# A change to a kernel

A Trainium2 kernel in raw Bass. Each change is traced through the code before it is run; then its result is given, and at the end why.

## The inputs

From the reference program:

~~~python
kernel_name = 'mk_gnn_preln_d2_gnn_r64_512ac5'
~~~

The reference program's inputs, by name, type and shape:

~~~text
x: float32 [100000, 128]
src: int32 [25000]
dst: int32 [25000]
edge_attr_128: float32 [25000, 128]
L0_gnn_msg_W1: float32 [384, 128]
L0_gnn_msg_b1: float32 [128]
L0_gnn_msg_W2: float32 [128, 128]
L0_gnn_msg_b2: float32 [128]
L0_gnn_upd_W1: float32 [256, 128]
L0_gnn_upd_b1: float32 [128]
L0_gnn_upd_W2: float32 [128, 128]
L0_gnn_upd_b2: float32 [128]
L0_gnn_ln_gamma: float32 [128]
L0_gnn_ln_beta: float32 [128]
L1_gnn_u: float32 [64, 128]
L1_gnn_W1a: float32 [256, 256]
L1_gnn_b1a: float32 [256]
L1_gnn_W1b: float32 [256, 128]
L1_gnn_b1b: float32 [128]
L1_gnn_W2a: float32 [384, 256]
L1_gnn_b2a: float32 [256]
L1_gnn_W2b: float32 [256, 128]
L1_gnn_b2b: float32 [128]
~~~

## The kernel

This version passes the check below. Parts that the changes do not touch are left out, as marked.

~~~python
from contextlib import ExitStack
import concourse.bass as bass
from concourse import mybir
F32 = mybir.dt.float32
BF16 = mybir.dt.bfloat16
I32 = mybir.dt.int32
ALU = mybir.AluOpType
ACT = mybir.ActivationFunctionType
P = 128
TILES = 4
GROUP = TILES * P
LN_EPS = 1e-5
NO_ROW = 1 << 20
class At:
    def __init__(self, turn, slot, per):
        self.turn, self.slot, self.per = turn, slot, per
    @staticmethod
    def number(i, per):
        return At(i // per, i % per, per)
    def __add__(self, lag):
        return At(self.turn + (self.slot + lag) // self.per, (self.slot + lag) % self.per, self.per)
    @property
    def index(self):
        return self.turn * self.per + self.slot
    @property
    def done(self):
        return self.turn * self.per + (self.slot + 1)
    def ring(self, n):
        return self.slot % n
    def uses(self, n, each=1):
        return self.turn * (self.per // n * each) + (self.slot // n + 1) * each
    def inside(self, groups):
        return not isinstance(self.turn, int) or 0 <= self.index < groups
    def quarter(self):
        return self.slot % 4, At(self.turn, self.slot // 4, self.per // 4)
def steps(eng, body, first, end, loop_turns, per):
    a, b = loop_turns
    if b > a:
        for i in range(first, a * per):
            body(At.number(i, per))
        with eng.Fori(a, b) as turn:
            for slot in range(per):
                body(At(turn, slot, per))
    for i in range(b * per if b > a else first, end):
        body(At.number(i, per))
def ring_landed(g, n, dmas=1):
    return g.uses(n, 16 * dmas)
def build(nc, x, edge_attr_T, src_cols, dst_cols, next_cols, dst_rows, prev_rows,
          bias_columns, bias_rows_f, free_rows, msg_W1, msg_W2, upd_W1, upd_W2, W1a, W1b, W2a, W2b, out):
    n_nodes, D = x.shape
    NG = -(-n_nodes // GROUP)
    EG = src_cols.shape[0]
    n_edges = EG * GROUP
    assert D == P and NG > 12 and EG >= 8
    x1_table = nc.dram_tensor("x1_scratch", [n_nodes + n_edges, D], F32, kind="Internal").ap()
    x1, x1_edge = x1_table[0:n_nodes, :], x1_table[n_nodes:n_nodes + n_edges, :]
    MAP_COLS = -(-n_nodes // P)
    row_map = nc.dram_tensor("row_map_scratch", [P * MAP_COLS, 1], I32, kind="Internal").ap()
    edge_row_d = nc.dram_tensor("edge_row_scratch", [EG, P, TILES], I32, kind="Internal").ap()
    src_row_d = nc.dram_tensor("src_row_scratch", [EG, P, TILES], I32, kind="Internal").ap()
    same_d = nc.dram_tensor("same_scratch", [EG, GROUP], F32, kind="Internal").ap()
    rcount_d = nc.dram_tensor("rcount_scratch", [EG, GROUP], F32, kind="Internal").ap()
    counts_d = nc.dram_tensor("counts_scratch", [2, EG, GROUP], BF16, kind="Internal").ap()
    rowidx_d = nc.dram_tensor("rowidx_scratch", [EG, P, TILES], I32, kind="Internal").ap()
    carry_d = nc.dram_tensor("carry_scratch", [3, EG + 1], F32, kind="Internal").ap()
    ctx = ExitStack()
    with ctx:
        def sb(name, shape, dt=F32):
            return ctx.enter_context(nc.sbuf_tensor(name, shape, dt))
        def sem(name):
            return ctx.enter_context(nc.semaphore(name))
        def sems(prefix, names):
            return {n: sem(f"{prefix}_{n}") for n in names.split()}
        def slot_sems(name, n):
            return [sem(f"{name}{k}") for k in range(n)]
# ... lines 76 to 113 left out
        def take(n):
            n_taken[0] += n
            return room[n_taken[0] - n:n_taken[0]]
# ... lines 117 to 126 left out
        a_mT, a_sum, a_uT = take(1), take(2), take(1)
        a_t, a_that, a_scaled, a_new, a_same = take(1), take(1), take(1), take(1), take(1)
        n_taken[0] = 0
        b_xs, b_xd, b_xb, b_new = take(4), take(4), take(4), take(4)
# ... lines 131 to 139 left out
        class Norms:
            def __init__(self, name):
                def two(what, *shape):
                    return [sb(f"{name}_{what}{k}", [P, 12, *shape]) for k in range(2)]
                self.stats = two("stats", 6)
                self.both, self.diff, self.sq = two("both"), two("diff"), two("sq")
                self.mean, self.sumsq, self.sd, self.rstd, self.shift = (
                    two("mean"), two("sumsq"), two("sd"), two("rstd"), two("shift"))
        node_norms, edge_norms = Norms("nn"), Norms("en")
        bank = [ctx.enter_context(nc.psum_tensor(f"bank{k}", big, F32)) for k in range(8)]
        hT_ps, v0_ps, v1_ps, o_ps, d_ps = bank[0:5]
# ... lines 151 to 154 left out
        L = sems("lists", "idx idx_out count ends_out ends_in carry carry_out carry_in rcount rcount_out")
        W = sems("folded", "pe dve rows_in")
        N = sems("n", "stats link var sd norms xn hT_ps hT u_ps uT d_ps t that scaled xb x1 "
                      "x1n h1T_ps h1T v0_ps v1_ps v0T v1T o_ps out")
        n_x_in, n_x1_stored, n_out_stored = slot_sems("n_x_in", 4), slot_sems("n_x1_stored", 8), slot_sems("n_out_stored", 2)
        A = sems("a", "stats t_stats link var sd norms xsn xdn s_ps d_ps sT dT m_ps mT sum u_ps uT o_ps xb t that scaled new")
# ... lines 161 to 166 left out
        B = sems("b", "stats link var sd norms xsn xdn s_ps d_ps sT dT m_ps mT z_ps zT sum agg u_ps uT o_ps xb new")
        b_src_in, b_scattered, b_outidx_in = (slot_sems(f"b_{w}", 4) for w in ("src_in", "scattered", "outidx_in"))
        b_idx_in, b_xd_in, b_attr_in, b_same_in = (slot_sems(f"b_{w}_in", n) for w, n in (("idx", 4), ("xd", 4), ("attr", 2), ("same", 2)))
        N_WEIGHT_DMAS = 9
        N_COL_DMAS = 2
        MAP_TURNS = -(-EG // 4)
        A_STEPS = (-8, max(NG + 9, 4 * (EG + 2), 8 * MAP_TURNS + 2 * (EG + 1)))
        A_LOOP = (2, min((NG - 4) // 8, (EG - 2) // 2))
        SET_STEPS, SET_LOOP = (0, 8 * MAP_TURNS), (2, min(A_LOOP[1], (EG - 1) // 4))
        GET_STEPS, GET_LOOP = (8 * MAP_TURNS, A_STEPS[1]), (MAP_TURNS + 1, min(A_LOOP[1], MAP_TURNS + (EG - 1) // 4))
        B_STEPS, B_LOOP = (-4, EG + 3), (1, (EG - 4) // 4)
        def all_landed(eng, slots, groups, dmas=1):
            for k, s in enumerate(slots):
                eng.wait_ge(s, 16 * dmas * len(range(k, groups, len(slots))))
        def first_phase_done(eng):
            eng.wait_ge(N["out"], NG)
            eng.wait_ge(A["new"], EG)
            all_landed(eng, n_x1_stored, NG)
            all_landed(eng, n_out_stored, NG)
            all_landed(eng, a_stored, EG)
        def wait_all(eng, pairs):
            for _, count_ in pairs:
                if not isinstance(count_, int):
                    eng.lower_val(count_)
            eng.wait_ge(ident_ready, 2)
            for semaphore, count_ in pairs:
                eng.wait_ge(semaphore, count_)
        NO_LOOP = (0, 0)
        def map_group(i):
            return At(i.turn, i.slot // 2, 4)
        def last_group(g):
            return isinstance(g.turn, int) and g.index == NG - 1
        def node_rows(t, g):
            rows = t[n_nodes - GROUP:n_nodes, :] if last_group(g) else t[bass.ds(g.index * GROUP, GROUP), :]
            return rows.rearrange("(p j) f -> p (j f)", p=P)
        def edge_rows(t, g):
            return t[bass.ds(g.index * GROUP, GROUP), :].rearrange("(j p) f -> p j f", p=P)
        def tiles(t):
            return t[:, :].rearrange("p (j f) -> p j f", j=TILES)
        def tile(t, j):
            return t[:, j * P:(j + 1) * P]
        def list_row(t, g):
            return t[bass.ds(g.index, 1), :].broadcast_to([P, GROUP])
        def idx_cols(t, g):
            return t[bass.ds(g.index, 1), :, :].rearrange("o p j -> (o p) j")
        block = ctx.enter_context(nc.Block())
        @block.sync
        def _(sp):
            def list_loads():
                sp.dma_start(cols[:, :], bias_columns).then_inc(bias_cols_in, 16)
                sp.dma_start(bias_f[:, :, :], bias_rows_f.rearrange("(o b) f -> o b f", o=1)).then_inc(bias_cols_in, 16)
                sp.dma_start(dstc[:, :, :], dst_cols.rearrange("g p j -> p g j")).then_inc(edge_lists_in, 16)
                sp.dma_start(nextc[:, :, :], next_cols.rearrange("g p j -> p g j")).then_inc(edge_lists_in, 16)
                sp.dma_start(dstr, dst_rows).then_inc(edge_lists_in, 16)
                sp.dma_start(prevr, prev_rows).then_inc(edge_lists_in, 16)
# ... lines 222 to 232 left out
                    sp.dma_start(edge_row_d.rearrange("g p j -> p g j"), edge_row[:, :, :]).then_inc(L["idx_out"], 16)
                    sp.wait_ge(L["idx_out"], 48)
                    sp.wait_ge(L["count"], 2)
                    sp.dma_start(carry_d[0:1, 0:EG].rearrange("o g -> g o"), count[:, GROUP - 1:GROUP]).then_inc(L["ends_out"], 16)
                    sp.dma_start(carry_d[1:2, 0:EG].rearrange("o g -> g o"), through[:, GROUP - 1:GROUP]).then_inc(L["ends_out"], 16)
                    sp.wait_ge(L["ends_out"], 32)
                    sp.dma_start(ends[:, 0, :], carry_d[0:1, 0:EG]).then_inc(L["ends_in"], 16)
                    sp.dma_start(ends[:, 1, :], carry_d[1:2, 0:EG]).then_inc(L["ends_in"], 16)
                if i == 2:
                    sp.wait_ge(L["carry"], 2)
                    sp.dma_start(carry_d[2:3, :], carries[:, :]).then_inc(L["carry_out"], 16)
                    sp.wait_ge(L["carry_out"], 16)
                    sp.dma_start(carry_in[:, :], carry_d[2:3, 0:EG].rearrange("o g -> g o")).then_inc(L["carry_in"], 16)
                    sp.wait_ge(W["dve"], 8)
                    for k in range(6):
                        sp.dma_start(msg_upd_rows[k:k + 1, :], msg_upd_parts[:, k % 3, :]).then_inc(W["rows_in"], 16)
                if i == 4:
                    sp.wait_ge(L["rcount"], 3)
                    sp.dma_start(counts_d[0], counts_hi).then_inc(L["idx_out"], 16)
                    sp.dma_start(counts_d[1], counts_lo).then_inc(L["idx_out"], 16)
                    sp.wait_ge(L["idx_out"], 80)
                if i == 6:
                    sp.wait_ge(L["rcount"], 5)
                    sp.dma_start(rcount_d, rcount).then_inc(L["rcount_out"], 16)
            def step(i):
                g = i + 3
                if g.inside(NG):
                    if (g + -4).inside(NG):
                        sp.wait_ge(N["xb"], (g + -4).done)
                        sp.wait_ge(N["xn"], (g + -4).done)
                    sp.dma_start(n_x[g.ring(4)][:, :], node_rows(x, g)).then_inc(n_x_in[g.ring(4)], 16)
                if isinstance(i.turn, int):
                    list_stores(i.index)
                q, e = i.quarter()
                f = e + 2
                if q == 0 and f.inside(EG):
                    r = f.ring(2)
                    if (f + -2).inside(EG):
                        sp.wait_ge(a_xs_in[r], ring_landed(f + -2, 2, TILES))
                        sp.wait_ge(a_xd_in[r], ring_landed(f + -2, 2, TILES))
                    sp.dma_start(srcidx[r][:, :], idx_cols(src_cols, f)).then_inc(a_idx_in[r], 16)
                    sp.dma_start(dstidx[r][:, :], idx_cols(dst_cols, f)).then_inc(a_idx_in[r], 16)
                f = e
                if q == 1 and f.inside(EG):
                    if (f + -1).inside(EG):
                        sp.wait_ge(A["sum"], (f + -1).done)
                    sp.dma_start(a_same[0][:, :], list_row(same_d, f)).then_inc(a_same_in[0], 16)
                f = e + -1
                if q == 0 and f.inside(EG):
                    if (f + -1).inside(EG):
                        wait_all(sp, [(A["u_ps"], (f + -1).done)])
                    for part in range(2):
                        sp.dma_start(a_counts[3 * part:3 * part + 3, :],
                                     counts_d[part][bass.ds(f.index, 1), :].broadcast_to([3, GROUP])).then_inc(a_counts_in, 16)
                f = e + -2
                if q == 2 and f.inside(EG):
                    sp.wait_ge(A["new"], f.done)
                    sp.dma_start(edge_rows(x1_edge, f), tiles(a_new[0])).then_inc(a_stored[0], 16)
                f = e + 1
                if q == 3 and f.inside(EG):
                    r = f.ring(2)
                    if (f + -2).inside(EG):
                        sp.wait_ge(A["m_ps"], (f + -2).done)
                    sp.dma_start(a_attrT[r][:, :], edge_attr_T[:, bass.ds(f.index * GROUP, GROUP)]).then_inc(a_attr_in[r], 16)
                g = i + -3
                if g.inside(NG):
                    sp.wait_ge(N["x1"], g.done)
                    if last_group(g):
                        p = g + -1
                        sp.wait_ge(n_x1_stored[p.ring(8)], ring_landed(p, 8))
                    sp.dma_start(node_rows(x1, g), n_x1[g.ring(8)][:, :]).then_inc(n_x1_stored[g.ring(8)], 16)
                g = i + -8
                if g.inside(NG):
                    sp.wait_ge(N["out"], g.done)
                    if last_group(g):
                        p = g + -1
                        sp.wait_ge(n_out_stored[p.ring(2)], ring_landed(p, 2))
                    sp.dma_start(node_rows(out, g), n_out[g.ring(2)][:, :]).then_inc(n_out_stored[g.ring(2)], 16)
            def map_set_loads(m):
                r = m.ring(2)
                if (m + -2).inside(EG):
                    wait_all(sp, [(map_set[r], ring_landed(m + -2, 2, TILES))])
                sp.dma_start(map_idx[r][:, :], idx_cols(rowidx_d, m)).then_inc(map_set_in[r], 16)
                sp.dma_start(map_rows[r][:, :], idx_cols(edge_row_d, m)).then_inc(map_set_in[r], 16)
            def map_set_step(i):
                step(i)
                m = map_group(i)
                if isinstance(m.turn, int) and m.index == 0 and i.slot == 0:
                    map_set_loads(m)
                if i.slot % 2 == 0 and (m + 1).inside(EG):
                    map_set_loads(m + 1)
            def map_get_step(i):
                step(i)
                m = map_group(i) + (1 - 4 * MAP_TURNS)
                if i.slot % 2 == 0 and m.inside(EG):
                    r = m.ring(2)
                    if (m + -2).inside(EG):
                        wait_all(sp, [(map_got[r], ring_landed(m + -2, 2, TILES))])
                    sp.dma_start(map_idx[r][:, :], idx_cols(src_cols, m)).then_inc(map_get_in[r], 16)
                m = map_group(i) + (-1 - 4 * MAP_TURNS)
                if i.slot % 2 == 0 and m.inside(EG):
                    r = m.ring(2)
                    wait_all(sp, [(map_got[r], ring_landed(m, 2, TILES))])
                    sp.dma_start(idx_cols(src_row_d, m), map_rows[r][:, :]).then_inc(map_stored[r], 16)
            steps(sp, step, A_STEPS[0], -2, NO_LOOP, 8)
            list_loads()
            steps(sp, step, -2, SET_STEPS[0], NO_LOOP, 8)
            steps(sp, map_set_step, *SET_STEPS, SET_LOOP, 8)
            all_landed(sp, map_set, EG, TILES)
            sp.dma_start(map_idx[0][:, :], idx_cols(src_cols, At.number(0, 4))).then_inc(map_get_in[0], 16)
            steps(sp, map_get_step, *GET_STEPS, GET_LOOP, 8)
# ... lines 344 to 380 left out
        def _(pe):
            def transpose4(ps, src):
                for j in range(TILES):
                    last = pe.transpose(tile(ps, j), tile(src, j), ident[:, :])
                return last
            def product(ps, weights, h, parts):
                for k, (row, part) in enumerate(parts):
                    last = pe.matmul(ps[:, :], weights[:, row, h * P:(h + 1) * P], part[:, :],
                                     start=(k == 0), stop=(k == len(parts) - 1))
                return last
            def rows_product(ps, bias, parts, weights):
                if bias is not None:
                    pe.matmul(ps[:, :], ones3[:, :], bias_rows[:, bias, :], start=True, stop=False)
                for j in range(TILES):
                    for h, part in enumerate(parts):
                        last_of = h == len(parts) - 1
                        last = pe.matmul(tile(ps, j), tile(part, j), weights[:, h, :], start=(bias is None and h == 0),
                                         stop=(last_of and (bias is None or j == TILES - 1)))
                return last
# ... lines 400 to 478 left out
            pe.wait_ge(b2a_ready, 1)
            steps(pe, step, 0, 1, NO_LOOP, 8)
            pe.wait_ge(W["dve"], 1)
            pe.matmul(bank[7][:, 2 * P:3 * P], msg_W2T[:, :], upd_W1s[:, 1, :], start=True, stop=True)
            pe.matmul(bank[7][0:1, 3 * P:4 * P], cols[:, MSG_B2:MSG_B2 + 1], upd_W1s[:, 1, :], start=True, stop=True
                      ).then_inc(W["pe"], 1)
            steps(pe, step, 1, A_STEPS[1], A_LOOP, 8)
            def edge_step(i):
                ta_ps, tb_ps, z_ps, d_ps = bank[0:4]
                m_ps, u_ps = bank[4:6], bank[6:8]
                g = i
                if g.inside(EG):
                    r = g.ring(2)
                    pe.wait_ge(B["sT"], g.done)
                    pe.wait_ge(b_attr_in[r], ring_landed(g, 2))
                    product(m_ps[0], W1as, 0, [(0, b_sT[r]), (1, b_attrT[r])])
                    product(m_ps[1], W1as, 1, [(0, b_sT[r]), (1, b_attrT[r])]).then_inc(B["m_ps"], 1)
                g = i + -1
                if g.inside(EG):
                    r = g.ring(2)
                    pe.wait_ge(B["dT"], g.done)
                    pe.wait_ge(B["agg"], g.done)
                    product(u_ps[0], W2as, 0, [(0, b_dT[r]), (1, b_agg[r])])
                    product(u_ps[1], W2as, 1, [(0, b_dT[r]), (1, b_agg[r])]).then_inc(B["u_ps"], 1)
                g = i
                if g.inside(EG):
                    r = g.ring(2)
                    pe.wait_ge(B["mT"], g.done)
                    product(z_ps, W1bs, 0, [(0, b_mT[0][r]), (1, b_mT[1][r])]).then_inc(B["z_ps"], 1)
                g = i + 1
                if g.inside(EG):
                    r = g.ring(2)
                    pe.wait_ge(B["xsn"], g.done)
                    transpose4(ta_ps, b_xsn[r]).then_inc(B["s_ps"], 1)
                    pe.wait_ge(B["xdn"], g.done)
                    transpose4(tb_ps, b_xdn[r]).then_inc(B["d_ps"], 1)
                g = i + -1
                if g.inside(EG):
                    r = g.ring(2)
                    if (g + -1).inside(EG):
                        pe.wait_ge(B["new"], (g + -1).done)
                    pe.wait_ge(B["uT"], g.done)
                    rows_product(d_ps, None, [b_uT[0][r], b_uT[1][r]], W2bs).then_inc(B["o_ps"], 1)
            first_phase_done(pe)
            steps(pe, edge_step, *B_STEPS, B_LOOP, 4)
        @block.scalar
        def _(act):
            def relu(out_, in_, bias=None):
                if bias is None:
                    return act.activation(out_[:, :], in_[:, :], ACT.Relu)
                return act.activation(out_[:, :], in_[:, :], ACT.Relu, bias=bias)
            def col(k):
                return cols[:, k:k + 1]
            def root(norms, r):
                return act.activation(norms.sd[r][:, :], norms.sumsq[r][:, :], ACT.Sqrt, bias=eps[:, :], scale=1.0 / D)
            def norm(norms, r, stream, dst, src):
                for j in range(TILES):
                    c = stream * TILES + j
                    last = act.activation(tile(dst, j), tile(src, j), ACT.Identity,
                                          bias=norms.shift[r][:, c:c + 1], scale=norms.rstd[r][:, c:c + 1])
                return last
            act.dma_start(free_b[:, :, :], free_rows.rearrange("(o k) f -> o k f", o=1).broadcast_to([P, 3, P])
                          ).then_inc(weights_in, 16)
            for dst, src in ((upd_W1s, upd_W1), (upd_W2s, upd_W2), (W2as, W2a), (W2bs, W2b),
                             (msg_W1s, msg_W1), (msg_W2s, msg_W2), (W1as, W1a), (W1bs, W1b)):
                act.dma_start(dst[:, :, :], src.rearrange("(k p) n -> p k n", p=P)).then_inc(weights_in, 16)
            act.wait_ge(const_ready, 5)
            def step(i):
                q, e = i.quarter()
                g = i + -6
                if g.inside(NG):
                    act.wait_ge(N["v0_ps"], g.done)
                    relu(n_v0T[g.ring(2)], v0_ps, b2a_full[:, 0:1]).then_inc(N["v0T"], 1)
                    act.wait_ge(N["v1_ps"], g.done)
                    relu(n_v1T[g.ring(2)], v1_ps, b2a_full[:, 1:2]).then_inc(N["v1T"], 1)
                f = e + -1
                if q == 1 and f.inside(EG):
                    act.wait_ge(A["u_ps"], f.done)
                    relu(a_uT[0], a_ps[2], col(UPD_B1)).then_inc(A["uT"], 1)
                g = i + -5
                if g.inside(NG):
                    act.wait_ge(N["h1T_ps"], g.done)
                    relu(n_h1T[g.ring(2)], hT_ps).then_inc(N["h1T"], 1)
                g = i
                if g.inside(NG):
                    act.wait_ge(N["u_ps"], g.done)
                    relu(n_uT[g.ring(2)], v0_ps, col(UPD_B1)).then_inc(N["uT"], 1)
                b = i + 1
                if b.inside(NG + 5):
                    act.wait_ge(N["norms"], b.done)
                g = i + -2
                if g.inside(NG):
                    if (g + -2).inside(NG):
                        act.wait_ge(N["scaled"], (g + -2).done)
                    norm(node_norms, b.ring(2), 1, n_that[g.ring(2)], n_t[g.ring(2)]).then_inc(N["that"], 1)
                g = i + -4
                if g.inside(NG):
                    if (g + -2).inside(NG):
                        act.wait_ge(N["h1T_ps"], (g + -2).done)
                    norm(node_norms, b.ring(2), 2, n_x1n[g.ring(2)], n_x1[g.ring(8)]).then_inc(N["x1n"], 1)
                b = i + 2
                if b.inside(NG + 5):
                    act.wait_ge(N["var"], b.done)
                    root(node_norms, b.ring(2)).then_inc(N["sd"], 1)
                g = i + 1
                if g.inside(NG):
                    act.wait_ge(N["hT_ps"], g.done)
                    relu(n_hT[g.ring(2)], hT_ps).then_inc(N["hT"], 1)
                f = e
                if q == 2 and f.inside(EG):
                    act.wait_ge(A["m_ps"], f.done)
                    if (f + -1).inside(EG):
                        act.wait_ge(A["sum"], (f + -1).done)
                    relu(a_mT[0], a_ps[0], col(MSG_B1)).then_inc(A["mT"], 1)
                f = e + -2
                if q == 0 and f.inside(EG):
                    act.wait_ge(A["norms"], e.done)
                    if (f + -1).inside(EG):
                        act.wait_ge(A["scaled"], (f + -1).done)
                    norm(edge_norms, e.ring(2), 2, a_that[0], a_t[0]).then_inc(A["that"], 1)
                b = e + 1
                if q == 3 and b.inside(EG + 2):
                    act.wait_ge(A["var"], b.done)
                    root(edge_norms, b.ring(2)).then_inc(A["sd"], 1)
                f = e
                if q == 1 and f.inside(EG):
                    act.wait_ge(A["s_ps"], f.done)
                    relu(a_sT[0], a_ps[0]).then_inc(A["sT"], 1)
                    act.wait_ge(A["d_ps"], f.done)
                    relu(a_dT[f.ring(2)], a_ps[1]).then_inc(A["dT"], 1)
            steps(act, step, A_STEPS[0], 0, NO_LOOP, 8)
            act.wait_ge(bias_cols_in, 16 * N_COL_DMAS)
            act.wait_ge(b2a_ready, 1)
            steps(act, step, 0, A_STEPS[1], A_LOOP, 8)
            def edge_step(i):
                ta_ps, tb_ps, z_ps, d_ps = bank[0:4]
                m_ps, u_ps = bank[4:6], bank[6:8]
                g = i
                if g.inside(EG):
                    r = g.ring(2)
                    act.wait_ge(B["m_ps"], g.done)
                    relu(b_mT[0][r], m_ps[0], col(B1A))
                    relu(b_mT[1][r], m_ps[1], col(B1A + 1)).then_inc(B["mT"], 1)
                g = i + -1
                if g.inside(EG):
                    r = g.ring(2)
                    act.wait_ge(B["u_ps"], g.done)
                    relu(b_uT[0][r], u_ps[0], b2a_full[:, 0:1])
                    relu(b_uT[1][r], u_ps[1], b2a_full[:, 1:2]).then_inc(B["uT"], 1)
                g = i
                if g.inside(EG):
                    r = g.ring(2)
                    act.wait_ge(B["z_ps"], g.done)
                    if (g + -2).inside(EG):
                        act.wait_ge(B["sum"], (g + -2).done)
                    act.activation(b_zT[r][:, :], z_ps[:, :], ACT.Identity, bias=col(B1B)).then_inc(B["zT"], 1)
                g = i + 2
                if g.inside(EG):
                    act.wait_ge(B["var"], g.done)
                    root(edge_norms, g.ring(2)).then_inc(B["sd"], 1)
                g = i + 1
                if g.inside(EG):
                    r = g.ring(2)
                    act.wait_ge(B["s_ps"], g.done)
                    relu(b_sT[r], ta_ps).then_inc(B["sT"], 1)
                    act.wait_ge(B["d_ps"], g.done)
                    relu(b_dT[r], tb_ps).then_inc(B["dT"], 1)
            first_phase_done(act)
            steps(act, edge_step, *B_STEPS, B_LOOP, 4)
        @block.vector
        def _(dve):
            def stats(norms, r, stream, src):
                for j in range(TILES):
                    last = dve.bn_stats(norms.stats[r][:, stream * TILES + j, :], tile(src, j))
                return last
            def variances(norms, r, link, n):
                s = norms.stats[r]
                dve.tensor_tensor(norms.diff[r][:, :], s[:, :, 1], s[:, :, 4], ALU.subtract).then_inc(link, 1)
                dve.tensor_tensor(norms.both[r][:, :], s[:, :, 2], s[:, :, 5], ALU.add)
                dve.wait_ge(link, 3 * n - 2)
                dve.scalar_tensor_tensor(out=norms.sq[r][:, :], in0=norms.diff[r][:, :], scalar=D / 4.0,
                                         in1=norms.diff[r][:, :], op0=ALU.mult, op1=ALU.mult).then_inc(link, 1)
                dve.scalar_tensor_tensor(out=norms.mean[r][:, :], in0=norms.diff[r][:, :], scalar=-0.5, in1=s[:, :, 1],
                                         op0=ALU.mult, op1=ALU.add)
                dve.wait_ge(link, 3 * n - 1)
                return dve.tensor_tensor(norms.sumsq[r][:, :], norms.sq[r][:, :], norms.both[r][:, :], ALU.add)
            def invert(norms, r, link, n):
                dve.reciprocal(norms.rstd[r][:, :], norms.sd[r][:, :]).then_inc(link, 1)
                dve.wait_ge(link, 3 * n)
                return dve.scalar_tensor_tensor(out=norms.shift[r][:, :], in0=norms.mean[r][:, :], scalar=-1.0,
                                                in1=norms.rstd[r][:, :], op0=ALU.mult, op1=ALU.mult)
            def norm(norms, r, stream, dst, src):
                for j in range(TILES):
                    c = stream * TILES + j
                    last = dve.tensor_scalar(tile(dst, j), tile(src, j), norms.mean[r][:, c:c + 1],
                                             norms.rstd[r][:, c:c + 1], ALU.subtract, ALU.mult)
                return last
            for norms in (node_norms, edge_norms):
                for r in range(2):
                    dve.memset(norms.stats[r][:, :, :], 0.0).then_inc(const_ready, 1)
# ... lines 679 to 712 left out
            def step(i):
# ... lines 714 to 719 left out
                if g.inside(NG):
                    norm(node_norms, b.ring(2), 0, n_xn[g.ring(4)], n_x[g.ring(4)]).then_inc(N["xn"], 1)
                if q == 0 and e.inside(EG + 2):
                    dve.wait_ge(A["sd"], e.done)
                    invert(edge_norms, e.ring(2), A["link"], e.done).then_inc(A["norms"], 1)
                if q == 1 and e.inside(EG):
                    if (e + -1).inside(EG):
                        dve.wait_ge(A["s_ps"], (e + -1).done)
                    norm(edge_norms, e.ring(2), 0, a_xsn[0], a_xs[e.ring(2)]).then_inc(A["xsn"], 1)
                    norm(edge_norms, e.ring(2), 1, a_xdn[e.ring(2)], a_xd[e.ring(2)]).then_inc(A["xdn"], 1)
                g = i + -7
                if g.inside(NG):
                    dve.wait_ge(N["o_ps"], g.done)
                    if (g + -2).inside(NG):
                        dve.wait_ge(n_out_stored[g.ring(2)], ring_landed(g + -2, 2))
                    dve.tensor_tensor(n_out[g.ring(2)][:, :], o_ps[:, :], n_x1[g.ring(8)][:, :], ALU.add
                                      ).then_inc(N["out"], 1)
                g = i + -1
                if g.inside(NG):
                    dve.wait_ge(N["d_ps"], g.done)
                    if (g + -2).inside(NG):
                        dve.wait_ge(N["that"], (g + -2).done)
                    dve.scalar_tensor_tensor(out=n_t[g.ring(2)][:, :], in0=n_xn[g.ring(4)][:, :], scalar=0.0,
                                             in1=d_ps[:, :], op0=ALU.max, op1=ALU.add).then_inc(N["t"], 1)
                f = e + -1
                if q == 0 and f.inside(EG):
                    dve.wait_ge(a_same_in[0], ring_landed(f, 1))
                    dve.wait_ge(A["mT"], f.done)
                    before = 0.0
                    if (f + -1).inside(EG):
                        dve.wait_ge(A["sum"], (f + -1).done)
                        before = a_sum[(f + -1).ring(2)][:, GROUP - 1:GROUP]
                    dve.tensor_tensor_scan(a_sum[f.ring(2)][:, :], a_same[0][:, :], a_mT[0][:, :], before,
                                           ALU.mult, ALU.add).then_inc(A["sum"], 1)
                b = i + 2
                r = b.ring(2)
                g, last = b, None
                if g.inside(NG):
                    dve.wait_ge(n_x_in[g.ring(4)], ring_landed(g, 4))
                    last = stats(node_norms, r, 0, n_x[g.ring(4)])
                g = i + -3
                if g.inside(NG):
                    dve.wait_ge(N["x1"], g.done)
                    last = stats(node_norms, r, 2, n_x1[g.ring(8)])
                g = i + -1
                if g.inside(NG):
                    dve.wait_ge(N["t"], g.done)
                    last = stats(node_norms, r, 1, n_t[g.ring(2)])
                if b.inside(NG + 5):
                    last.then_inc(N["stats"], 1)
                    dve.wait_ge(N["stats"], b.done)
                    variances(node_norms, r, N["link"], b.done).then_inc(N["var"], 1)
                eb = e + 1
                if q == 2 and eb.inside(EG):
                    dve.wait_ge(a_xs_in[eb.ring(2)], ring_landed(eb, 2, TILES))
                    stats(edge_norms, eb.ring(2), 0, a_xs[eb.ring(2)])
                    dve.wait_ge(a_xd_in[eb.ring(2)], ring_landed(eb, 2, TILES))
                    stats(edge_norms, eb.ring(2), 1, a_xd[eb.ring(2)]).then_inc(A["stats"], 1)
                f = e + -1
                if q == 3 and f.inside(EG):
                    dve.wait_ge(A["o_ps"], f.done)
                    dve.scalar_tensor_tensor(out=a_t[0][:, :], in0=a_xdn[f.ring(2)][:, :], scalar=0.0,
                                             in1=a_ps[2][:, :], op0=ALU.max, op1=ALU.add).then_inc(A["t"], 1)
                if q == 3 and eb.inside(EG + 2):
                    if f.inside(EG):
                        dve.wait_ge(A["t"], f.done)
                        stats(edge_norms, eb.ring(2), 2, a_t[0]).then_inc(A["t_stats"], 1)
                        dve.wait_ge(A["t_stats"], f.done)
                    if eb.inside(EG):
                        dve.wait_ge(A["stats"], eb.done)
                    variances(edge_norms, eb.ring(2), A["link"], eb.done).then_inc(A["var"], 1)
                g = i
                if g.inside(NG):
                    if (g + -4).inside(NG):
                        dve.wait_ge(N["x1"], (g + -4).done)
                    dve.tensor_tensor(tiles(n_xb[g.ring(4)]), tiles(n_x[g.ring(4)]), beta_b.unsqueeze(1).broadcast_to([P, TILES, P]),
                                      ALU.add).then_inc(N["xb"], 1)
                if isinstance(i.turn, int):
                    edge_counts(i.index)
            steps(dve, step, A_STEPS[0], -2, NO_LOOP, 8)
            dve.wait_ge(bias_cols_in, 16 * N_COL_DMAS)
            def wide(k):
                return bias_parts[:, k, :, :].rearrange("o b (j f) -> o b j f", j=TILES)
            rests = [bias_f[:, :, :], bias_rest[:, 0, :, :], bias_rest[:, 1, :, :]]
            n = 0
            for k in range(3):
                for b in range(2):
                    dve.tensor_copy(wide(k)[:, b, :, :],
                                    rests[k][:, b, :].unsqueeze(1).broadcast_to([1, TILES, P])).then_inc(bias_chain, 1)
                n += 2
                dve.wait_ge(bias_chain, n)
                if k < 2:
                    dve.tensor_tensor(rests[k + 1], rests[k], wide(k)[:, :, 0, :], ALU.subtract).then_inc(bias_chain, 1)
                    n += 1
                    dve.wait_ge(bias_chain, n)
            steps(dve, step, -2, 0, NO_LOOP, 8)
            dve.wait_ge(W["pe"], 1)
            dve.tensor_tensor(b2a_full[:, :], bank[7][:, 0:2], cols[:, B2A:B2A + 2], ALU.add).then_inc(b2a_ready, 1)
            dve.wait_ge(edge_lists_in, 64)
            dve.tensor_tensor(samec[:, :, :], dstc[:, :, :], nextc[:, :, :], ALU.is_equal).then_inc(L["idx"], 1)
            dve.wait_ge(L["idx"], 1)
            dve.scalar_tensor_tensor(out=rowidx[:, :, :], in0=samec[:, :, :], scalar=float(NO_ROW), in1=dstc[:, :, :],
                                     op0=ALU.mult, op1=ALU.add).then_inc(L["idx"], 1)
            dve.tensor_tensor(samer, dstr, prevr, ALU.is_equal).then_inc(L["idx"], 1)
            dve.wait_ge(L["idx"], 3)
            dve.tensor_tensor_scan(count, samer, ones_r, 0.0, ALU.mult, ALU.add).then_inc(L["count"], 1)
            dve.tensor_tensor_scan(through, samer, zeros_r, 1.0, ALU.mult, ALU.add).then_inc(L["count"], 1)
            dve.tensor_copy(msg_W2T[:, :], bank[7][:, P:2 * P]).then_inc(W["dve"], 1)
            dve.wait_ge(weights_in, 16 * N_WEIGHT_DMAS)
            steps(dve, step, 0, A_STEPS[1], A_LOOP, 8)
            def edge_step(i):
                d_ps = bank[3]
                g = i + -1
                if g.inside(EG):
                    r = g.ring(2)
                    dve.wait_ge(b_same_in[r], ring_landed(g, 2, 2))
                    dve.wait_ge(B["zT"], g.done)
# ... lines 837 to 845 left out
                if g.inside(EG):
                    dve.wait_ge(B["sd"], g.done)
                    r = g.ring(2)
                    invert(edge_norms, r, B["link"], g.done).then_inc(B["norms"], 1)
                    norm(edge_norms, r, 0, b_xsn[r], b_xs[g.ring(4)]).then_inc(B["xsn"], 1)
                    norm(edge_norms, r, 1, b_xdn[r], b_xd[g.ring(4)]).then_inc(B["xdn"], 1)
                g = i + 2
                if g.inside(EG):
                    r = g.ring(2)
                    dve.wait_ge(b_src_in[g.ring(4)], ring_landed(g, 4, TILES))
                    stats(edge_norms, r, 0, b_xs[g.ring(4)])
                    dve.wait_ge(b_xd_in[g.ring(4)], ring_landed(g, 4))
                    stats(edge_norms, r, 1, b_xd[g.ring(4)]).then_inc(B["stats"], 1)
                    dve.wait_ge(B["stats"], g.done)
                    variances(edge_norms, r, B["link"], g.done).then_inc(B["var"], 1)
                g = i + -2
                if g.inside(EG):
# ... lines 863 to 871 left out
        def _(pool):
            pool.memset(ident[:, :], 0.0).then_inc(ident_ready, 1)
            pool.wait_ge(ident_ready, 1)
            pool.affine_select(out=ident[:, :], in_=ident[:, :], compare_op=ALU.not_equal, fill=1.0, base=0,
                               pattern=[[-1, P]], channel_multiplier=1).then_inc(ident_ready, 1)
            pool.iota(own_row[:, :], pattern=[[1, MAP_COLS]], base=0, channel_multiplier=MAP_COLS).then_inc(ident_ready, 1)
            pool.iota(edge_row[:, :, :], pattern=[[GROUP, EG], [P, TILES]], base=n_nodes, channel_multiplier=1
                      ).then_inc(ident_ready, 1)
            def over_tiles(dst, src, row, op):
                return pool.tensor_tensor(tiles(dst), tiles(src), row.unsqueeze(1).broadcast_to([P, TILES, P]), op)
            def gather(dst, table, idx, j, semaphore):
                pool.indirect_dma_start(out=tile(dst, j), out_offset=None, in_=table,
                                        in_offset=bass.IndirectOffsetOnAxis(ap=idx[:, j:j + 1], axis=0)
                                        ).then_inc(semaphore, 16)
            def scatter(table, idx, src, semaphore):
                for j in range(TILES):
                    pool.indirect_dma_start(out=table, in_=tile(src, j), in_offset=None,
                                            out_offset=bass.IndirectOffsetOnAxis(ap=idx[:, j:j + 1], axis=0),
                                            bounds_check=n_nodes - 1, oob_is_err=False).then_inc(semaphore, 16)
            def step(i):
                q, e = i.quarter()
                g = i + -2
                if g.inside(NG):
                    s = g.ring(2)
                    pool.wait_ge(N["that"], g.done)
                    over_tiles(n_scaled[s], n_that[s], gamma_b, ALU.mult).then_inc(N["scaled"], 1)
                    pool.wait_ge(N["scaled"], g.done)
                    if (g + -8).inside(NG):
                        pool.wait_ge(N["out"], (g + -8).done)
                        pool.wait_ge(n_x1_stored[g.ring(8)], ring_landed(g + -8, 8))
                    pool.wait_ge(N["xb"], g.done)
                    pool.tensor_tensor(n_x1[g.ring(8)][:, :], n_scaled[s][:, :], n_xb[g.ring(4)][:, :], ALU.add
                                       ).then_inc(N["x1"], 1)
                f = e + 2 if q else e + 1
                r = f.ring(2)
                if f.inside(EG):
                    first = q in (1, 3)
                    if first:
                        waits = [(a_idx_in[r], ring_landed(f, 2, 2))]
                        if (f + -2).inside(EG):
                            waits.append((A["xsn" if q == 1 else "xdn"], (f + -2).done))
                            if q == 3:
                                waits.append((A["xb"], (f + -2).done))
                        wait_all(pool, waits)
                    for j in ((0, 1) if first else (2, 3)):
                        if q in (1, 2):
                            gather(a_xs[r], x, srcidx[r], j, a_xs_in[r])
                        else:
                            gather(a_xd[r], x, dstidx[r], j, a_xd_in[r])
                if q == 2 and e.inside(EG):
                    pool.wait_ge(a_xd_in[e.ring(2)], ring_landed(e, 2, TILES))
                    if (e + -2).inside(EG):
                        pool.wait_ge(A["new"], (e + -2).done)
                    over_tiles(a_xb[e.ring(2)], a_xd[e.ring(2)], beta_b, ALU.add).then_inc(A["xb"], 1)
                f = e + -2
                if q == 1 and f.inside(EG):
                    pool.wait_ge(A["that"], f.done)
                    if (f + -1).inside(EG):
                        pool.wait_ge(A["new"], (f + -1).done)
                    over_tiles(a_scaled[0], a_that[0], gamma_b, ALU.mult).then_inc(A["scaled"], 1)
                    pool.wait_ge(A["scaled"], f.done)
                    if (f + -1).inside(EG):
                        pool.wait_ge(a_stored[0], ring_landed(f + -1, 1))
                    pool.tensor_tensor(a_new[0][:, :], a_scaled[0][:, :], a_xb[f.ring(2)][:, :], ALU.add
                                       ).then_inc(A["new"], 1)
            def map_set_step(i):
                m = map_group(i)
                r, half = m.ring(2), i.slot % 2
                if m.inside(EG):
                    if half == 0:
                        wait_all(pool, [(map_set_in[r], ring_landed(m, 2, 2))])
                    for j in (2 * half, 2 * half + 1):
                        pool.indirect_dma_start(out=row_map, in_=map_rows[r][:, j:j + 1], in_offset=None,
                                                out_offset=bass.IndirectOffsetOnAxis(ap=map_idx[r][:, j:j + 1], axis=0),
                                                bounds_check=n_nodes - 1, oob_is_err=False).then_inc(map_set[r], 16)
                step(i)
            def map_get_step(i):
                m = map_group(i) + -4 * MAP_TURNS
                r, half = m.ring(2), i.slot % 2
                if m.inside(EG):
                    if half == 0:
                        waits = [(map_get_in[r], ring_landed(m, 2))]
                        if (m + -2).inside(EG):
                            waits.append((map_stored[r], ring_landed(m + -2, 2)))
                        wait_all(pool, waits)
                    for j in (2 * half, 2 * half + 1):
                        pool.indirect_dma_start(out=map_rows[r][:, j:j + 1], out_offset=None, in_=row_map,
                                                in_offset=bass.IndirectOffsetOnAxis(ap=map_idx[r][:, j:j + 1], axis=0)
                                                ).then_inc(map_got[r], 16)
                step(i)
            steps(pool, step, A_STEPS[0], 0, NO_LOOP, 8)
            pool.wait_ge(weights_in, 16 * N_WEIGHT_DMAS)
            pool.wait_ge(map_own_in, 16)
            steps(pool, map_set_step, *SET_STEPS, SET_LOOP, 8)
            all_landed(pool, map_set, EG, TILES)
            steps(pool, map_get_step, *GET_STEPS, GET_LOOP, 8)
            first_phase_done(pool)
            def edge_step(i):
                g = i + 3
                if g.inside(EG):
                    r = g.ring(4)
                    waits = [(b_idx_in[r], ring_landed(g, 4))]
                    if (g + -4).inside(EG):
                        waits.append((B["xsn"], (g + -4).done))
                    wait_all(pool, waits)
                    for j in range(TILES):
                        gather(b_xs[r], x1_table, srcidx[r], j, b_src_in[r])
                g = i + 1
                if g.inside(EG):
                    r = g.ring(4)
                    pool.wait_ge(b_xd_in[r], ring_landed(g, 4))
# ... lines 983 to 991 left out
def kernel(**inputs):
# ... lines 993 to 995 left out
    a = {k: np.ascontiguousarray(v) for k, v in inputs.items()}
    n_edges = a["src"].shape[0]
    groups = -(-n_edges // GROUP)
    pad = groups * GROUP - n_edges
    def padded(v, fill):
        return np.concatenate([v, np.full((pad,) + v.shape[1:], fill, v.dtype)])
    def columns(v):
        return np.ascontiguousarray(v.reshape(groups, TILES, P).transpose(0, 2, 1))
    dst, none = a["dst"], np.full(1, -1, a["dst"].dtype)
    arrays = {
        "x": a["x"],
        "edge_attr_T": np.ascontiguousarray(padded(a["edge_attr_128"], 0).T),
        "src_cols": columns(padded(a["src"], 0)),
        "dst_cols": columns(padded(dst, 0)),
        "next_cols": columns(padded(np.concatenate([dst[1:], none]), 0)),
        "dst_rows": padded(dst, -1).reshape(groups, GROUP),
        "prev_rows": padded(np.concatenate([none, dst[:-1]]), -2).reshape(groups, GROUP),
    }
    columns_of = [a["L0_gnn_msg_b1"], a["L0_gnn_msg_b2"], a["L0_gnn_upd_b1"], a["L1_gnn_b1a"], a["L1_gnn_b1b"],
# ... lines 1015 to 1023 left out
    aps = {k: nc.dram_tensor(k, v.shape, mybir.dt.from_np(v.dtype), kind="ExternalInput").ap() for k, v in arrays.items()}
    out = nc.dram_tensor("out", a["x"].shape, F32, kind="ExternalOutput").ap()
# ... lines 1026 to 1029 left out
~~~

## The check

Each version is built for the chip and then run in the instruction-level simulator with its race detector on. The run must end, and the outputs must be finite and agree with the reference within bounds. A version can fail by a data race, a semaphore race, a deadlock, NaN or inf, wrong values, a read of memory that it has not written, or a refusal by the build. The simulator fills memory that was never written with NaN and refuses most reads of bytes that still belong to an earlier tile.

## Change 1, to the kernel above

~~~diff
--- before.py
+++ after.py
@@ -285,7 +285,7 @@
                         sp.dma_start(a_counts[3 * part:3 * part + 3, :],
                                      counts_d[part][bass.ds(f.index, 1), :].broadcast_to([3, GROUP])).then_inc(a_counts_in, 16)
                 f = e + -2
-                if q == 2 and f.inside(EG):
+                if q == 3 and f.inside(EG):
                     sp.wait_ge(A["new"], f.done)
                     sp.dma_start(edge_rows(x1_edge, f), tiles(a_new[0])).then_inc(a_stored[0], 16)
                 f = e + 1
@@ -531,8 +531,8 @@
                 return cols[:, k:k + 1]
             def root(norms, r):
                 return act.activation(norms.sd[r][:, :], norms.sumsq[r][:, :], ACT.Sqrt, bias=eps[:, :], scale=1.0 / D)
-            def norm(norms, r, stream, dst, src):
-                for j in range(TILES):
+            def norm(norms, r, stream, dst, src, which=range(TILES)):
+                for j in which:
                     c = stream * TILES + j
                     last = act.activation(tile(dst, j), tile(src, j), ACT.Identity,
                                           bias=norms.shift[r][:, c:c + 1], scale=norms.rstd[r][:, c:c + 1])
@@ -591,11 +591,13 @@
                         act.wait_ge(A["sum"], (f + -1).done)
                     relu(a_mT[0], a_ps[0], col(MSG_B1)).then_inc(A["mT"], 1)
                 f = e + -2
-                if q == 0 and f.inside(EG):
+                if q == 1 and f.inside(EG):
                     act.wait_ge(A["norms"], e.done)
                     if (f + -1).inside(EG):
                         act.wait_ge(A["scaled"], (f + -1).done)
-                    norm(edge_norms, e.ring(2), 2, a_that[0], a_t[0]).then_inc(A["that"], 1)
+                    norm(edge_norms, e.ring(2), 2, a_that[0], a_t[0], (0, 1))
+                if q == 1 and f.inside(EG):
+                    norm(edge_norms, e.ring(2), 2, a_that[0], a_t[0], (2, 3)).then_inc(A["that"], 1)
                 b = e + 1
                 if q == 3 and b.inside(EG + 2):
                     act.wait_ge(A["var"], b.done)
@@ -924,7 +926,7 @@
                         pool.wait_ge(A["new"], (e + -2).done)
                     over_tiles(a_xb[e.ring(2)], a_xd[e.ring(2)], beta_b, ALU.add).then_inc(A["xb"], 1)
                 f = e + -2
-                if q == 1 and f.inside(EG):
+                if q == 2 and f.inside(EG):
                     pool.wait_ge(A["that"], f.done)
                     if (f + -1).inside(EG):
                         pool.wait_ge(A["new"], (f + -1).done)
~~~

### Trace

1. The hunks, in order.
 - Sync `step`: the store of `a_new[0]` into `x1_edge` (waits `A["new"]`, increments `a_stored[0]`) goes from q 2 to q 3.
 - Scalar `norm`: new argument `which`, default `range(TILES)`.
 - Scalar `step`: the norm of `a_t[0]` into `a_that[0]` goes from q 0 to q 1 and is split into tiles (0, 1) and (2, 3). Only the second half increments `A["that"]`.
 - Pool `step`: the block for `f = e + -2` that makes `a_scaled[0]` and `a_new[0]` (increments `A["scaled"]`, `A["new"]`) goes from q 1 to q 2.

2. `which`. Columns are `c = stream * TILES + j`, so stream 2 gives 8, 9, then 10, 11. All four tiles of `a_that[0]` are written, with one increment per group as before. The other callers pass five arguments and keep all four tiles. Operands are the same SBUF tensors. This closes.

3. Scalar norm at q 1. It reads `norms.shift` and `rstd` at `e.ring(2)`, which the Vector queue inverts at q 0 of e; `act.wait_ge(A["norms"], e.done)` covers that. They are next inverted at e+2, after `A["sd"]`, whose `root` comes later on the Scalar queue than this norm. The ring is safe.

4. Could `a_t[0]` be overwritten before this later read? The Vector queue writes group e-1 at q 3 of e, behind `A["o_ps"]`. The relu into `a_uT[0]` for e-1 now comes before the norm in the q 1 step, so that path no longer covers the norm by itself. At i = 11 (e = 2, q 3), the node block has g = 10 and waits `N["that"]` for group 8, which the Scalar queue produces in step 10, after the norm of step 9. With the strict FIFO the Trainium skill gives ScalarE, that covers the read while node groups last. After NG is exhausted, the cover may depend on left-out lines, the PE `step` among them; this stays open for the tail.

5. Pool block at q 2. For e = 2, f = 0: it waits `A["that"]` >= 1, made by Scalar at i = 9, and `(f + -1)` is outside, so there are no more edge waits. Its own inputs are available. What else stands in Pool's q 2 step? Before it is the block
 `if q == 2 and e.inside(EG):` with `if (e + -2).inside(EG): pool.wait_ge(A["new"], (e + -2).done)`.
 This guards the overwrite of `a_xb[e.ring(2)]`.

6. Run it by hand, i = 4e + q.
 - i = 2 (e = 0): (e-2) is outside, no wait; `A["xb"]` becomes 1. The new block has f = -2 and does nothing.
 - i = 6 (e = 1): (e-2) = -1, no wait; `A["xb"]` becomes 2. f = -1, nothing.
 - i = 10 (e = 2): (e-2) = 0 is inside EG (EG >= 8). Pool waits `A["new"]` >= `At(0).done` = 1.
 
 Who has incremented `A["new"]` by then? The printed producer is the Pool line `pool.tensor_tensor(a_new[0]...).then_inc(A["new"], 1)` for f = e-2. In the earlier version group 0 was made at i = 9. Now it is made at i = 10, below the wait, on the same queue. `A["new"]` is 0, so Pool cannot pass its own wait.

7. Can another engine raise `A["new"]`? Sync only waits on it, and `first_phase_done` only waits. The omitted regions of Pool's queue are in `edge_step`, reached after this. The arithmetic of `At` does not alter the result: i = 10 is turn 1, slot 2; `quarter()` gives q = 2 and e = At(0, 2, ...) or its equal with index 2, because per becomes 2 and turn 1, slot 0 has index 2. `e + -2` gives turn 0, slot 0, done 1. The step is before the dynamic loop, which begins at turn 2, and `map_set_step` calls `step(i)` for it.

8. Sync store at q 3. For e = 2 at i = 11 it waits `A["new"]` >= 1 and then stores; it also blocks for ever. Its reuse guard, `a_stored[0]` on Pool for f-1, is in the right order: Sync q 3 of e-1 precedes Pool q 2 of e. No separate fault there.

9. Weighing. The self-wait at Pool's i = 10 is met on every schedule: one in-order queue waits for an increment placed after the wait. Work on the other queues drains up to their dependence on Pool, then nothing advances. The possible `a_t[0]` race lies only in a late tail that is never reached, and at i = 11 node semaphores order it. The forecast is a deadlock in the first phase, with Pool stopped on `A["new"]`.

Verdict before the run: it deadlocks (chance of passing: 2 in 100).

### Result

The version deadlocked.

~~~text
DeadlockException: Deadlock detected!
simulate(): machine quiescent with 16 timeline(s) still parked — deadlock:
  core 0 I-207: parked on SemWait { wait: SyncWait { sync_type: semaphore, id: 182, ant_name: Some("a_new"), wait_mode: sem_ge_imm, wait_value: Some(1), wait_reg: None }, receive_overhead_ns: 0 }
  core 0 I-2093: parked on SemWait { wait: SyncWait { sync_type: semaphore, id: 145, ant_name: Some("n_out"), wait_mode: sem_ge_imm, wait_value: Some(6), wait_reg: None }, receive_overhead_ns: 12 }
  core 0 I-4130: parked on SemWait { wait: SyncWait { sync_type: semaphore, id: 123, ant_name: Some("n_var"), wait_mode: sem_ge_imm, wait_value: Some(15), wait_reg: None }, receive_overhead_ns: 8 }
  core 0 I-5821: parked on SemWait { wait: SyncWait { sync_type: semaphore, id: 159, ant_name: Some("n_out_stored1"), wait_mode: sem_ge_imm, wait_value: Some(32), wait_reg: None }, receive_overhead_ns: 7 }
[cut]
~~~

## Trying a fix

Step 6 found it: `I-207`, wanting `a_new` >= 1, fits Pool's `A["new"]` self-wait at i = 10 or Sync's starved store at i = 11; the message is cut. Producing before refilling `a_xb` cures it; a Vector wait settles step 4's open tail.

~~~diff
--- before.py
+++ after.py
@@ -781,4 +781,6 @@
                 if q == 3 and f.inside(EG):
                     dve.wait_ge(A["o_ps"], f.done)
+                    if (f + -1).inside(EG):
+                        dve.wait_ge(A["that"], (f + -1).done)
                     dve.scalar_tensor_tensor(out=a_t[0][:, :], in0=a_xdn[f.ring(2)][:, :], scalar=0.0,
                                              in1=a_ps[2][:, :], op0=ALU.max, op1=ALU.add).then_inc(A["t"], 1)
@@ -921,9 +923,4 @@
                         else:
                             gather(a_xd[r], x, dstidx[r], j, a_xd_in[r])
-                if q == 2 and e.inside(EG):
-                    pool.wait_ge(a_xd_in[e.ring(2)], ring_landed(e, 2, TILES))
-                    if (e + -2).inside(EG):
-                        pool.wait_ge(A["new"], (e + -2).done)
-                    over_tiles(a_xb[e.ring(2)], a_xd[e.ring(2)], beta_b, ALU.add).then_inc(A["xb"], 1)
                 f = e + -2
                 if q == 2 and f.inside(EG):
@@ -937,4 +934,9 @@
                     pool.tensor_tensor(a_new[0][:, :], a_scaled[0][:, :], a_xb[f.ring(2)][:, :], ALU.add
                                        ).then_inc(A["new"], 1)
+                if q == 2 and e.inside(EG):
+                    pool.wait_ge(a_xd_in[e.ring(2)], ring_landed(e, 2, TILES))
+                    if (e + -2).inside(EG):
+                        pool.wait_ge(A["new"], (e + -2).done)
+                    over_tiles(a_xb[e.ring(2)], a_xd[e.ring(2)], beta_b, ALU.add).then_inc(A["xb"], 1)
             def map_set_step(i):
                 m = map_group(i)
~~~

Pool now increments `A["new"]` for e-2 before waiting on it, then refills the same `a_xb` slot, still ahead of the q 3 gather that needs `A["xb"]`. The Vector wait at q 3 asks for the norm Scalar issues at q 1 of the same e, so no cycle appears. No tile is added and no count changes. The left-out PE steps, and one more wait in the loop, are the remaining risk; a pass is likely. Chance of passing: 88 in 100.

The patched version passed the check.

The run confirms the swap and the Vector wait together; neither was tested alone, and the patched version was not run on a chip. It cures the self-wait and keeps every move of change 1. The swap restores the old order of sum before refill, so Pool may not refill `a_xb` first. "settles step 4's open tail" holds for the order, but that the tail needed it is a guess at left-out lines.

## Why change 1 failed

A wait on an in-order queue cannot be met by an increment that stands only later on that queue. This comes from the code, with the Trainium skill's strict FIFO for this engine. Before change 1, the sum at q 1 stood one step ahead of the refill's wait at q 2. The skill's hang page names unsatisfiable semaphore waits as a cause, so a chip would hang too (not run).

The trace in hindsight. The forecast was right, by the real cause. Step 6 decided it, and step 7 confirmed the arithmetic. One remark is false: step 5 says that the moved block has no more edge waits, but it also waits `pool.wait_ge(A["scaled"], f.done)`, which its own line just above satisfies, so the forecast does not change. Step 8's claim that Sync also stops at i = 11 fits the `n_out_stored1` wait.

Step 4 left a doubt, resting on unprinted lines: whether the Vector queue could overwrite `a_t[0]` before Scalar's later read in the tail. The runs do not settle whether that could happen, since the failing run stopped before the tail. The patched version does not depend on it: `dve.wait_ge(A["that"], (f + -1).done)` orders that overwrite.

To carry over. When a block that increments a semaphore moves to a later slot of an in-order queue, list that queue's own waits on the semaphore and check, from the first trip where each is active, that the increments it counts still come before it, unless another queue can make them without waiting on this one.
